# A change to a kernel

A Trainium2 kernel in Tile. Each change is traced through the code before it is run; then its result is given, and at the end why.

## The inputs

From the reference program:

~~~python
kernel_name = 'mk_recurrent_d1_jaxref_r4_d0d26a'
~~~

The reference program's inputs, by name, type and shape:

~~~text
L0_attn_x: float32 [16, 512, 256]
L0_attn_v_w: float32 [256, 256]
L0_attn_v_b: float32 [256]
L0_attn_out_w: float32 [256, 256]
L0_attn_out_b: float32 [256]
L0_attn_qmod_w: float32 [256, 16]
L0_attn_qmod_b: float32 [16]
L0_attn_kmod_w: float32 [256, 16]
L0_attn_kmod_b: float32 [16]
L0_attn_gate_w: float32 [256, 256]
L0_attn_gate_b: float32 [256]
L0_attn_mod_w: float32 [256, 128]
L0_attn_mod_b: float32 [128]
L0_attn_mod_basis: float32 [8, 16, 16]
L0_attn_freqs: float32 [16, 16, 8, 2]
L0_attn_amps: float32 [16, 16, 8]
L0_attn_phases: float32 [16, 16, 8]
L0_attn_cq_w: float32 [256, 128]
L0_attn_ck_w: float32 [256, 128]
L0_attn_ffn_w1: float32 [256, 1024]
L0_attn_ffn_b1: float32 [1024]
L0_attn_ffn_w2: float32 [1024, 256]
L0_attn_ffn_b2: float32 [256]
L0_attn_ln1_g: float32 [256]
L0_attn_ln1_b: float32 [256]
L0_attn_ln2_g: float32 [256]
L0_attn_ln2_b: float32 [256]
L0_ffn_w_gate: float32 [704, 256]
L0_ffn_w_up: float32 [704, 256]
L0_ffn_w_down: float32 [256, 704]
~~~

## The kernel

This version passes the check below. Parts that the changes do not touch are left out, as marked.

~~~python
import math
from contextlib import ExitStack
import numpy as np
import concourse.bass as bass
import concourse.tile as tile
from concourse import mybir
from concourse.masks import make_identity
from concourse._compat import with_exitstack
F32 = mybir.dt.float32
I32 = mybir.dt.int32
F32R = mybir.dt.float32r
AF = mybir.ActivationFunctionType
ALU = mybir.AluOpType
AX = mybir.AxisListType
PSUM = bass.MemoryType.PSUM
DRAM = bass.MemoryType.DRAM
B, S, D = 16, 512, 256
H, M, W, R = 16, 16, 8, 8
HD = D // H
I_FF = 704
D_FF = 4 * D
ALPHA, MIX, STEP_A = 3.0, 0.15, 6.0
P = 128
NT = S // P
NC = D // P
CR = 8
SLOT = 32
VS = HD + 1
KS = 4 * CR + 4
KM = KS + 2
RV = 640
NEG = -1.0e30
LN_EPS = 1e-5
ROUND = 12582912.0
TURN = 6.283185
LEVEL = 6291456.0
EXPONENT = 0x7F800000
UNDER = 1.0 + 2.0**-22
@with_exitstack
def tile_block(ctx: ExitStack, tc: tile.TileContext, a: dict, pos: bass.AP, win: bass.AP, out: bass.AP):
    nc = tc.nc
    in_order = mybir.DependencyInfo(mybir.DependencyClass.NoSync, mybir.DependencyReason.DATA)
    class InOrder:
        def __init__(self, engine, fixed):
            self.engine, self.fixed, self.last = engine, fixed, None
        def follow(self, i):
            if self.fixed:
                if self.last is not None:
                    tc.add_manual_dep(i.ins, self.last.name, in_order, reason="order of an engine")
                self.last = i.ins
            return i
        def __getattr__(self, name):
            op = getattr(self.engine, name)
            return lambda *args, **kw: self.follow(op(*args, **kw))
    pe, dve = InOrder(nc.tensor, True), InOrder(nc.vector, False)
    def row_to_partitions(pool, src, n, name, eng=None):
        t = pool.tile([P, n], F32, name=name, tag=name)
        (eng or nc.sync).dma_start(out=t, in_=src.partition_broadcast(P))
        return t
    keep = ctx.enter_context(tc.tile_pool(name="keep", bufs=1))
    dram = ctx.enter_context(tc.tile_pool(name="scratch", bufs=1, space=DRAM))
    rstd = [keep.tile([P, NT], F32, name=f"rs{b}", tag=f"rs{b}") for b in range(B)]
    nmr = [keep.tile([P, NT], F32, name=f"nmr{b}", tag=f"nmr{b}") for b in range(B)]
    ident = keep.tile([P, P], F32, name="ident", tag="ident")
    make_identity(nc, ident)
    mhalf = keep.tile([P, NT], F32, name="mhalf", tag="mhalf")
    nc.gpsimd.memset(mhalf, -0.5)
    rv = dram.tile([B, H, RV], F32, name="rv", tag="rv")
    sb = ctx.enter_context(tc.tile_pool(name="sb", bufs=1))
    ps_m = ctx.enter_context(tc.tile_pool(name="ps_m", bufs=1, space=PSUM))
    ps_s = ctx.enter_context(tc.tile_pool(name="ps_s", bufs=1, space=PSUM))
    ps_c = ctx.enter_context(tc.tile_pool(name="ps_c", bufs=1, space=PSUM))
    ps = ctx.enter_context(tc.tile_pool(name="ps", bufs=3, space=PSUM))
    def load_x(b, t=None):
        if t is None:
            t = sb.tile([P, NT, D + 2], F32, name=f"x_{b}", tag="x", bufs=2)
        nc.sync.dma_start(out=t[:, :, :D], in_=a["x"][b].rearrange("(t p) d -> p t d", p=P))
        return t
    def statistics(mv, src):
        st = sb.tile([P, nc.vector.BN_STATS_DIM], F32, name="st", tag="st", bufs=2)
        dve.bn_stats(st, src)
        dve.bn_aggr(mv, st)
    def inverse_deviation(rs, var):
        nc.gpsimd.tensor_scalar(rs, var, LN_EPS, None, ALU.add)
        nc.gpsimd.tensor_tensor(rs, rs, mhalf[:, : rs.shape[1]], ALU.pow)
    def statistics_of(b, x):
        for t in range(NT):
            statistics(x[:, t, D : D + 2], x[:, t, :D])
        inverse_deviation(rstd[b], x[:, :, D + 1])
        nc.gpsimd.tensor_scalar(nmr[b], x[:, :, D], -1.0, None, ALU.mult)
        nc.gpsimd.tensor_tensor(nmr[b], nmr[b], rstd[b], ALU.mult)
    def layernorm(src, mean, rs, gain, bias):
        dve.scalar_tensor_tensor(src, src, mean, gain, ALU.subtract, ALU.mult)
        dve.scalar_tensor_tensor(src, src, rs, bias, ALU.mult, ALU.add)
    x_first = load_x(0)
    FR = 2 * 32 + H
    pos_sb = sb.tile([FR, S], F32, name="pos_sb", tag="ct0")
    fr = sb.tile([FR, M * W], F32, name="fr", tag="xqT")
    fr2 = sb.tile([H, M * W, 2], F32, name="fr2", tag="sl", bufs=2)
# ... lines 100 to 105 left out
    wq = keep.tile([P, NC, P], F32, name="wq", tag="wq")
    wk = keep.tile([P, NC, P], F32, name="wk", tag="wk")
    wm = keep.tile([P, NC, 64], F32, name="wm", tag="wm")
    m_bias = keep.tile([64, 1], F32, name="m_bias", tag="m_bias")
    wv = keep.tile([P, NC, D], F32, name="wv", tag="wv")
    wo = keep.tile([P, NC, D], F32, name="wo", tag="wo")
# ... lines 112 to 115 left out
    for at, name in ((0, "qmod"), (32, "kmod")):
# ... lines 117 to 119 left out
    NF = D_FF // P
    w1 = keep.tile([P, NC, D_FF], F32, name="w1", tag="w1")
    w2 = keep.tile([P, NF, D], F32, name="w2", tag="w2")
    fb1 = keep.tile([P, NF], F32, name="fb1", tag="fb1")
    sums = keep.tile([P, P], F32R, name="sums", tag="sums")
    rows = keep.tile([P, 3, D], F32R, name="rows", tag="rows")
    NI = (I_FF + P - 1) // P
    i_rows = [min(P, I_FF - i * P) for i in range(NI)]
    wgT = keep.tile([P, NC, I_FF], F32, name="wgT", tag="wgT")
    wuT = keep.tile([P, NC, I_FF], F32, name="wuT", tag="wuT")
    wdT = keep.tile([P, NI, D], F32, name="wdT", tag="wdT")
    v_aug = [keep.tile([P, NT, H, VS], F32, name=f"va{i}", tag=f"va{i}") for i in range(2)]
    def fp4_stages(dst, src, n, width):
        nb = width // 16
        widest = 2 * D if width <= 2 * D else I_FF
        def temporary(name, columns):
            return sb.tile([P, widest // columns], F32, name=f"{name}{widest}", tag=f"{name}{widest}")[
                :n, : width // columns
            ]
        amax, scale, inv = (temporary(x, 16) for x in ("amax", "scale", "inv"))
        def blocks(t):
            return t.rearrange("p (n k) -> p n k", k=16)
        def per_block(t):
            return t.unsqueeze(2).to_broadcast([n, nb, 16])
        dve.tensor_reduce(amax, blocks(src), AX.X, ALU.max, apply_absolute_value=True)
        dve.tensor_scalar(inv, amax, UNDER / 6.0, UNDER * 1e-12, ALU.mult, ALU.max)
        dve.reciprocal(inv, inv)
        nc.gpsimd.tensor_tensor(blocks(dst), blocks(src), per_block(inv), ALU.mult)
        nc.gpsimd.tensor_scalar(scale, amax, 1.0 / 6.0, 1e-12, ALU.mult, ALU.max)
        yield
        m = sb.tile([P, I_FF], F32, name="m", tag="m")[:n, :width]
        dve.tensor_scalar(m.bitcast(I32), dst.bitcast(I32), EXPONENT, None, ALU.bitwise_and)
        dve.tensor_scalar(m, m, 1.0, LEVEL, ALU.max, ALU.mult)
        yield
        dve.tensor_tensor(dst, dst, m, ALU.add)
        yield
        dve.tensor_tensor(dst, dst, m, ALU.subtract)
        nc.gpsimd.tensor_tensor(blocks(dst), blocks(dst), per_block(scale), ALU.mult)
    def fp4(dst, src, n, width):
        for _ in fp4_stages(dst, src, n, width):
            pass
    def bank(name):
        return ps.tile([P, 512], F32, name=name, tag="mm")
    mm = pe.matmul
    def turn(dst, src, one=ident):
        pe.transpose(dst, src, one)
    mask = sb.tile([P, S], F32, name="mask", tag="mask")
# ... lines 167 to 171 left out
    q_d = [dram.tile([H, KS, S], F32, name=f"q_d{i}", tag=f"q_d{i}") for i in range(2)]
    k_d = [dram.tile([H, KM, S], F32, name=f"k_d{i}", tag=f"k_d{i}") for i in range(2)]
    units = sb.tile([2 * H, S], F32, name="units", tag="junk")
# ... lines 175 to 177 left out
        for image, at in ((q_d[i], own + 2), (k_d[i], own), (k_d[i], own + 4)):
            nc.sync.dma_start(out=image[:, at : at + 2, :], in_=units)
    cp = ps_c.tile([P, S], F32, name="cp", tag="cp")
    dve.memset(cp, 0.0)
    xns, vas, gates = {}, {}, {}
    later = []
    def caught_up():
        while later:
            later.pop(0)()
    SHARED = (((0, 0),), ((1, 0), (3, 384)), ((2, 0),))
    def biased(acc, i, lhs, rhs):
        mm(acc, sums, rows[:, i, :], start=True, stop=False)
        for c in range(len(lhs)):
            mm(acc, lhs[c], rhs[c], start=False, stop=(c == len(lhs) - 1))
    def project(b, x):
        xn = sb.tile([P, NT, D], F32, name=f"xn_{b}", tag="xn", bufs=3)
        xns[b] = xn
        for t in range(NT):
            nc.scalar.activation(
                xn[:, t, :], x[:, t, :D], AF.Identity, bias=nmr[b][:, t : t + 1], scale=rstd[b][:, t : t + 1]
            )
        xnT = sb.tile([P, NC, S], F32, name=f"xnT_{b}", tag="xnT")
        for c in range(NC):
            tp = bank(f"xtp_{b}_{c}")
            for t in range(NT):
                turn(tp[:, t * P : (t + 1) * P], xn[:, t, c * P : (c + 1) * P])
            if b == 0:
                nc.scalar.activation(xnT[:, c, :], tp, AF.Copy, accum_out=pooled_first[:, c : c + 1])
            else:
                nc.scalar.copy(xnT[:, c, :], tp)
            yield 0.43
        def halves(name, tag):
            return tuple(
                sb.tile([P, S], F32R, name=f"{name}_{half}_{b}", tag=t, bufs=n)
                for half, t, n in (("hi", "hi", 2), ("lo", tag, 1))
            )
        def split(acc, hi, lo, flip, scale, bias, places):
            step = slice(None, None, -1) if flip else slice(None)
            if bias is None:
                nc.scalar.activation(hi[:, step], acc, AF.Copy, scale=scale)
                op, by = ALU.mult, scale
            else:
                nc.scalar.activation(hi[:, step], acc, AF.Identity, bias=bias)
                op, by = ALU.add, bias
            def rest():
                dve.scalar_tensor_tensor(lo[:, step], acc, by, hi[:, step].bitcast(F32), op, ALU.subtract)
                for half, to in zip((hi, lo), places):
                    for place in to:
                        nc.sync.dma_start(out=place, in_=half.bitcast(F32))
            later.append(rest)
        def projected(w, n):
            acc = bank(f"qk_{b}_{w.name}")
            for c in range(NC):
                mm(acc[:n], w[:, c, :], xnT[:, c, :], start=(c == 0), stop=(c == NC - 1))
            return acc
        qi, ki = q_d[b % 2], k_d[b % 2]
        def content(image, *which):
            return [image[:, CR * i : CR * (i + 1), :] for i in which]
        acc = projected(wq, P)
        split(acc, *halves("q", "hT" if b > 1 else "lo"), True, MIX / math.sqrt(8.0), None, (content(qi, 0, 1), content(qi, 2, 3)))
        yield 1.71
        acc = projected(wk, P)
        split(acc, *halves("k", "lo"), False, 1.0, None, (content(ki, 0, 2), content(ki, 1, 3)))
        yield 1.71
        acc = projected(wm, 64)
        hi, lo = halves("m", "hT" if b > 1 else "lo")
        for p0, image, at, flip in ((0, qi, own, True), (32, ki, own + 2, False)):
# ... lines 245 to 247 left out
        va = v_aug[b % 2]
        vas[b] = va
        for t in range(NT):
            vp = bank(f"vp_{b}_{t}")
            biased(
                vp[:, :D], 0, [xnT[:, c, t * P : (t + 1) * P] for c in range(NC)], [wv[:, c, :] for c in range(NC)]
            )
            nc.scalar.copy(va[:, t, :, 0:HD], vp[:, :D].rearrange("p (h d) -> p h d", d=HD))
            yield 0.96
    def operands(b, g):
        qs, ks = [], []
        for pair in range(2):
            qT = sb.tile([P, S], F32R, name=f"qT_{b}_{g}_{pair}", tag="qT", bufs=4)
            kT = sb.tile([P, S], F32R, name=f"kT_{b}_{g}_{pair}", tag="kT", bufs=4)
            for i in range(2):
                h = 4 * g + 2 * pair + i
                nc.sync.dma_start(out=qT[64 * i : 64 * i + KS, :].bitcast(F32), in_=q_d[b % 2][h])
                nc.sync.dma_start(out=kT[64 * i : 64 * i + KM, :].bitcast(F32), in_=k_d[b % 2][h])
            qs.append(qT)
            ks.append(kT)
        mx = sb.tile([P, 4, NT], F32, name=f"mx_{b}_{g}", tag="mx", bufs=2)
        return qs, ks, mx
    def maxima(b, g, ops, step, pair):
        qs, ks, mx = ops
        acc = ps_m.tile([P, 2, S], F32, name=f"ms_{b}_{g}_{pair}_{step}", tag="ms")
        for t, at in SHARED[step]:
# ... lines 274 to 284 left out
        for t, at in SHARED[step]:
            n = S - t * P
            for i in range(2):
                junk = sb.tile([P, S], F32, name=f"junk_{b}_{g}_{pair}_{i}_{t}", tag="junk")
# ... lines 289 to 292 left out
    def subtracted(b, g, ops):
        qs, ks, mx = ops
        n = 4 * NT
        mp = bank(f"mp_{b}_{g}")
        turn(mp[:n, :P], mx.rearrange("p h t -> p (h t)"))
        hi = sb.tile([n, P], F32R, name=f"mhi_{b}_{g}", tag="mhi")
        lo = sb.tile([n, P], F32R, name=f"mlo_{b}_{g}", tag="mlo")
        nc.scalar.activation(hi, mp[:n, :P], AF.Copy, scale=-1.0)
        dve.scalar_tensor_tensor(lo, mp[:n, :P], -1.0, hi.bitcast(F32), ALU.mult, ALU.subtract)
        for pair in range(2):
            for i, half in enumerate((hi, lo)):
                nc.sync.dma_start(
                    out=qs[pair][KS + i :: 64, :].bitcast(F32).rearrange("h (t p) -> h t p", p=P),
                    in_=half[2 * pair * NT : 2 * (pair + 1) * NT, :].bitcast(F32),
                )
    def table_of(b, g):
        table = sb.tile([P, 4, S], F32, name=f"table_{b}_{g}", tag="table", bufs=2)
        line = rv[b, 4 * g, :]
        nc.sync.dma_start(out=table, in_=bass.AP(line.tensor, line.offset, [[1, P], [RV, 4], [1, S]]))
        return table
    def weights(b, g, ops, table, where, step, pair):
        qs, ks, mx = ops
        width = sum(S - j * P for j, at in SHARED[step])
        if pair == 0:
            pr = sb.tile([P, 4, width], F32, name=f"pr_{b}_{g}_{step}", tag=f"pr{step}", bufs=2 if step == 0 else 1)
# ... lines 318 to 320 left out
        pr = where[NT + step]
        acc = ps_s.tile([P, 2, S], F32, name=f"ws_{b}_{g}_{pair}_{step}", tag="ws")
        for j, at in SHARED[step]:
            n = S - j * P
            for i in range(2):
                p0 = 64 * i
                mm(
# ... lines 328 to 330 left out
                    start=True,
                    stop=True,
                    skip_group_check=True,
                )
        nc.scalar.activation(pr[:, 2 * pair : 2 * pair + 2, :], acc[:, :, :width], AF.Exp)
        mine = slice(2 * pair, 2 * pair + 2)
        for j, at in SHARED[step]:
            part = where[j][:, mine, :]
            nc.gpsimd.tensor_tensor(part, part, table[:, mine, j * P :], ALU.mult)
    def context(b, g, where):
        for j in range(NT):
            n = S - j * P
            for i in range(4):
                mm(
                    cp[SLOT * i : SLOT * i + VS, :n],
                    vas[b][:, j, 4 * g + i, :],
                    where[j][:, i, :],
                    start=(j == 0),
                    stop=(j == NT - 1),
                    skip_group_check=True,
                )
        ct = sb.tile([P, S], F32, name=f"ct_{b}_{g}", tag=f"ct{g}")
        nc.scalar.copy(ct[:, ::-1], cp)
        return ct
    def output(b, h, cts, half, mv):
        cTs = {}
        def normal(t):
            tp = bank(f"ctp_{b}_{t}").rearrange("p (h s) -> p h s", s=SLOT)
            for g in range(H // 4):
                turn(tp[:, 4 * g : 4 * g + 4, :].rearrange("p h s -> p (h s)"), cts[g][:, t * P : (t + 1) * P])
            rinv = sb.tile([P, H], F32, name=f"rinv_{b}_{t}", tag="rinv", bufs=2)
            dve.reciprocal(rinv, tp[:, :, HD])
            cx = sb.tile([P, H, HD], F32, name=f"cx_{b}_{t}", tag="cx", bufs=3)
            dve.tensor_tensor(cx, tp[:, :, 0:HD], rinv.unsqueeze(2).to_broadcast([P, H, HD]), ALU.mult)
            return cx.rearrange("p h d -> p (h d)")
        def turned(t, cx):
            t2 = bank(f"ct2_{b}_{t}")
            for c in range(NC):
                turn(t2[:, c * P : (c + 1) * P], cx[:, c * P : (c + 1) * P])
            cTs[t] = sb.tile([P, D], F32, name=f"cT_{b}_{t}", tag="cx", bufs=3)
            nc.scalar.copy(cTs[t], t2[:, :D])
        def product(t):
            op = bank(f"op_{b}_{t}")
            cT = cTs[t]
            biased(op[:, :D], 1, [cT[:, c * P : (c + 1) * P] for c in range(NC)], [wo[:, c, :] for c in range(NC)])
            later.append(lambda: add(t, op))
        def add(t, op):
            dve.tensor_tensor(h[:, t, :], op[:, :D], h[:, t, :], ALU.add)
            statistics(mv[:, t, :], h[:, t, :])
        first, second = 2 * half, 2 * half + 1
        cx = normal(first)
        yield 0.43
        cx2 = normal(second)
        yield 0.43
        turned(first, cx)
        yield 0.21
        turned(second, cx2)
        yield 0.21
        product(first)
        yield 0.96
        product(second)
        yield 0.96
    def normalised(b, h, half, mv):
        rs = sb.tile([P, 2], F32, name=f"rs1_{b}_{half}", tag="rs1")
        inverse_deviation(rs, mv[:, 2 * half : 2 * half + 2, 1])
        for i in range(2):
            t = 2 * half + i
            layernorm(h[:, t, :], mv[:, t, 0:1], rs[:, i : i + 1], g1, b1)
            yield
    def turned_h(b, h, half):
        hT = sb.tile([P, NC, 2 * P], F32, name=f"hT_{b}_{half}", tag="hT")
        tp = bank(f"htp_{b}_{half}")
        for c in range(NC):
            for t in range(2):
                turn(tp[:, (2 * c + t) * P : (2 * c + t + 1) * P], h[:, 2 * half + t, c * P : (c + 1) * P])
        nc.scalar.copy(hT.rearrange("p c t -> p (c t)"), tp)
        return hT
    def expand(b, half, hT):
        acts = []
        for f in range(NF):
            fp = bank(f"f1_{b}_{half}_{f}")
            for c in range(NC):
                mm(fp[:, : 2 * P], w1[:, c, f * P : (f + 1) * P], hT[:, c, :], start=(c == 0), stop=(c == NC - 1))
            act = sb.tile([P, 2 * P], F32, name=f"act_{b}_{half}_{f}", tag="act", bufs=NF + 2)
            nc.scalar.activation(act, fp[:, : 2 * P], AF.Gelu, bias=fb1[:, f : f + 1])
            acts.append(act)
        return acts
    def contract(b, h, half, acts, mv):
        def add(t, f2):
            dve.tensor_tensor(h[:, t, :], f2[:, :D], h[:, t, :], ALU.add)
            statistics(mv[:, t, :], h[:, t, :])
        for t in range(2 * half, 2 * half + 2):
            f2 = bank(f"f2_{b}_{t}")
            at = (t % 2) * P
            mm(f2[:, :D], sums, rows[:, 2, :], start=True, stop=False)
            for f in range(NF):
                mm(f2[:, :D], acts[f][:, at : at + P], w2[:, f, :], start=False, stop=(f == NF - 1))
                if f == NF - 1:
                    later.append(lambda t=t, f2=f2: add(t, f2))
                if f % 2:
                    yield 0.88
    def finish(b, h, half, mv, gated):
        for i in range(2):
            t = 2 * half + i
            rs = sb.tile([P, 1], F32, name=f"rs2_{b}_{t}", tag="rs2", bufs=2)
            inverse_deviation(rs, mv[:, t, 1:2])
            layernorm(h[:, t, :], mv[:, t, 0:1], rs, g2, b2)
            xr = sb.tile([P, D], F32, name=f"xr_{b}_{t}", tag="xr", bufs=1)
# ... lines 439 to 444 left out
    HI = I_FF // 2
    def quantised(b, t, count):
        xq = sb.tile([P, 2, D], F32, name=f"xq_{b}_{t}", tag="xq", bufs=2)
        src = xns[b][:, t : t + count, :].rearrange("p t d -> p (t d)")
        return xq, fp4_stages(xq.rearrange("p t d -> p (t d)")[:, : count * D], src, P, count * D)
    def turned_x(b, t, xq):
        xq = xq[:, t % 2, :]
        tp = bank(f"xqtp_{b}_{t}")
        for c in range(NC):
            turn(tp[:, c * P : (c + 1) * P], xq[:, c * P : (c + 1) * P])
        xqT = sb.tile([P, D], F32, name=f"xqT_{b}_{t}", tag="xqT")
        nc.scalar.copy(xqT, tp[:, :D])
        return xqT
    def hidden(b, t, xqT):
        hid = sb.tile([P, I_FF], F32, name=f"hid_{b}_{t}", tag="hid", bufs=2)
        def halves():
            for s in range(2):
                cut = slice(s * HI, (s + 1) * HI)
                if s == 1:
                    both = ps_s.tile([P, 2, S], F32, name=f"gu_{b}_{t}", tag="ws")
                    gp, up = both[:, 0, :], both[:, 1, :]
                else:
                    gp, up = bank(f"gp_{b}_{t}"), bank(f"up_{b}_{t}")
                for wT, acc in ((wgT, gp), (wuT, up)):
                    for c in range(NC):
                        mm(
                            acc[:, :HI],
                            xqT[:, c * P : (c + 1) * P],
                            wT[:, c, cut],
                            start=(c == 0),
                            stop=(c == NC - 1),
                        )
                sl = sb.tile([P, HI], F32, name=f"sl_{b}_{t}_{s}", tag="sl", bufs=2)
                nc.scalar.activation(sl, gp[:, :HI], AF.Silu)
                dve.tensor_tensor(hid[:, cut], up[:, :HI], sl, ALU.mult)
                yield
        return hid, halves(), fp4_stages(hid, hid, P, I_FF)
    def turned_hidden(b, t, hq):
        hqT = sb.tile([P, NI, P], F32, name=f"hqT_{b}_{t}", tag="hqT")
        for first, count in ((0, 4), (4, 2)):
            tp = bank(f"hqtp_{b}_{t}_{first}")
            for i in range(count):
                n = i_rows[first + i]
                turn(tp[:n, i * P : (i + 1) * P], hq[:, (first + i) * P : (first + i) * P + n])
            full = sum(i_rows[first + i] == P for i in range(count))
            nc.scalar.copy(hqT[:, first : first + full, :].rearrange("p i t -> p (i t)"), tp[:, : full * P])
            if full < count:
                n = i_rows[first + full]
                nc.scalar.copy(hqT[:n, first + full, :], tp[:n, full * P : (full + 1) * P])
        return hqT
    def gate(b, t, hqT):
        dp = bank(f"dp_{b}_{t}")
        for i in range(NI):
            n = i_rows[i]
            mm(dp[:, :D], hqT[:n, i, :], wdT[:n, i, :], start=(i == 0), stop=(i == NI - 1))
        nc.scalar.activation(gates[b][:, t, :], dp[:, :D], AF.Silu)
    class Work:
        def __init__(self, pieces):
            self.pieces, self.left = pieces, 0.0
        def spend(self, budget):
            self.left += budget
            while self.left > 0.0:
                cost = next(self.pieces, None)
                if cost is None:
                    break
                self.left -= cost
    def take(pieces, count):
        for _ in range(count):
            yield next(pieces)
    amps_rows = sb.tile([H, M * W], F32, name="amps_rows", tag="mhi")
    nc.scalar.dma_start(out=amps_rows, in_=a["amps"].rearrange("h m w -> h (m w)"))
    def early(n, name):
        return sb.tile([P, D], F32, name=name, tag="act", bufs=NF + 2)[:n]
# ... lines 518 to 520 left out
    mb = sb.tile([P, 1], F32, name="mb", tag="mb")
    basis = sb.tile([P, M], F32, name="basis", tag="basis")
    window = sb.tile([P, S], F32, name="window", tag="hT")
    zeros = sb.tile([P, 2, RV - S], F32, name="zeros", tag="mlo")
# ... lines 525 to 527 left out
    plain = sb.tile([1, 3, D], F32, name="plain", tag="pr1")
    low = sb.tile([1, 3, D], F32R, name="low", tag="hqT")
# ... lines 530 to 534 left out
    nc.scalar.copy(rows[0:1], plain)
    dve.tensor_tensor(low, plain, rows[0:1].bitcast(F32), ALU.subtract)
    nc.sync.dma_start(out=rows[1:2].bitcast(F32), in_=low.bitcast(F32))
    for t in v_aug:
        nc.gpsimd.memset(t, 1.0)
    pooled_first = sb.tile([P, NC], F32, name="pooled_first", tag="pooled_first")
    x_second = load_x(1)
    def raw_weights(name, parts):
        t = sb.tile([P, I_FF], F32, name=name, tag="hid", bufs=2)
        for to, cut, src in parts:
            nc.sync.dma_start(out=t[to, cut], in_=src)
        return t
    every = slice(0, P)
    def gate_and_up_weights():
        last, half = 5 * P, I_FF - 5 * P
        both = ((a["w_gate"], wgT), (a["w_up"], wuT))
        turning = None
        for i in range(6):
            if i < 4:
                (src, wT), first = both[i % 2], i // 2 * 2
                parts = [(every, slice(k * D, (k + 1) * D), src[(first + k) * P : (first + k + 1) * P, :]) for k in range(2)]
                places = [(wT[:, :, first * P : (first + 2) * P], 0, 2 * P)]
            elif i == 4:
                parts = [(every, slice(k * D, (k + 1) * D), both[k][0][last - P : last, :]) for k in range(2)]
                places = [(both[k][1][:, :, last - P : last], k * P, P) for k in range(2)]
            else:
                parts = [(slice(k * half, (k + 1) * half), slice(0, D), both[k][0][last:, :]) for k in range(2)]
                places = [(both[k][1][:, :, last:], k * half, half) for k in range(2)]
            width = D if i == 5 else 2 * D
            raw = raw_weights(f"raw_{i}", parts)
            fp4(raw[:, :width], raw[:, :width], P, width)
            if turning is not None:
                turn_weights(*turning)
            turning = (i, raw, width, places)
            yield 0.43
        turn_weights(*turning)
        yield 0.2
    def turn_weights(i, raw, width, places):
        tp = bank(f"wtp_{i}")
        rows_ = width // NC
        for k in range(width // D):
            for c in range(NC):
                turn(tp[:, c * rows_ + k * P : c * rows_ + (k + 1) * P], raw[:, k * D + c * P : k * D + (c + 1) * P])
        for to, at, n in places:
            nc.scalar.copy(to, tp[:, :width].rearrange("p (c n) -> p c n", c=NC)[:, :, at : at + n])
# ... lines 580 to 582 left out
    for _ in take(beginning, 5):
        caught_up()
    ops = operands(0, 0)
    def banded(name, free, pattern, base, width):
        t = sb.tile([P] + free, F32, name=name, tag=name)
        nc.gpsimd.memset(t, 1.0)
        nc.gpsimd.affine_select(
            out=t, in_=t, pattern=pattern, compare_op=ALU.is_ge, fill=0.0, base=base, channel_multiplier=1
        )
        nc.gpsimd.affine_select(
            out=t, in_=t, pattern=[[-k, n] for k, n in pattern], compare_op=ALU.is_ge, fill=0.0,
            base=width - 1 - base, channel_multiplier=-1,
        )
        return t
# ... lines 597 to 608 left out
    own_rows = sb.tile([FR, H], F32, name="own_rows", tag="mdT")
    dve.memset(own_rows, 0.0)
    for c in range(3):
        at = slice(32 * c, 32 * c + H)
        nc.scalar.copy(own_rows[at, :], ident[at, at])
        if c < 2:
            nc.scalar.copy(fr[at, :], fr2[:, :, c])
    nc.scalar.activation(pos_sb, pos_sb, AF.Copy, scale=1.0 / (2.0 * math.pi))
    frs = sb.tile([FR, H, M * W], F32, name="frs", tag="pr0", bufs=2)
# ... lines 618 to 622 left out
    amp = sb.tile([P, H, 2 * M], F32, name="amp", tag="junk")
# ... lines 624 to 633 left out
    def gate_tables(first, n, pT):
        md = bank(f"md_{first}")
        for c in range(NC):
            mm(md[:, :n], mw[:, c, :], pT[:, c, :], start=(c == 0), stop=(c == NC - 1))
        yield 0.5
        mdT = sb.tile([P, B], F32, name=f"mdT_{first}", tag="mdT")
        dve.tensor_scalar(mdT[:, :n], md[:, :n], mb, None, ALU.add)
        gp = bank(f"gl_{first}")
        for c in range(NC):
            mm(gp[:n, : H * M], pT[:, c, :], gw[c], start=(c == 0), stop=False)
        mm(gp[:n, : H * M], mdT[:, :n], mod.rearrange("p h m -> p (h m)"), start=False, stop=True)
        flat = early(n, f"gl_{first}")
        gl = flat.rearrange("b (h m) -> b h m", m=M)
        dve.tensor_tensor(flat, gp[:n, : H * M], gb[:n], ALU.add)
        mx = sb.tile([B, H], F32, name=f"gmx_{first}", tag="gmx")[:n]
        dve.tensor_reduce(mx, gl, AX.X, ALU.max)
        dve.tensor_tensor(gl, gl, mx.unsqueeze(2).to_broadcast([n, H, M]), ALU.subtract)
        nc.scalar.activation(gl, gl, AF.Exp)
        sm = sb.tile([B, H], F32, name=f"gsm_{first}", tag="gsm")[:n]
        dve.tensor_reduce(sm, gl, AX.X, ALU.add)
        dve.reciprocal(sm, sm)
        dve.tensor_tensor(gl, gl, sm.unsqueeze(2).to_broadcast([n, H, M]), ALU.mult)
        yield 0.6
        gT = bank(f"gT_{first}")
        for c in range(2):
            turn(gT[:, c * B : c * B + n], flat[:, c * P : (c + 1) * P], ident[:n, :n])
        yield 0.2
        own = early(P, f"own_{first}").rearrange("p (c n) -> p c n", c=2)
        dens = sb.tile([P, 2, S], F32, name=f"dens_{first}", tag="table", bufs=2)
        rows_ = H // 2 * n
        for c in range(2):
            mine = own[:, c, :rows_]
            dve.tensor_tensor(
                mine.rearrange("p (h b) -> p h b", b=n),
                gT[:, c * B : c * B + n].unsqueeze(1).to_broadcast([P, H // 2, n]),
                of_head.unsqueeze(2).to_broadcast([P, H // 2, n]),
                ALU.mult,
            )
            kn = bank(f"kern_{first}_{c}")
            mm(kn[:rows_], mine, kernels[:, c, :], start=True, stop=True)
            nc.scalar.activation(dens[:rows_, c, :], kn[:rows_], AF.Sigmoid, scale=STEP_A)
            dve.scalar_tensor_tensor(
                dens[:rows_, c, :], dens[:rows_, c, :], ALPHA, window[:rows_], ALU.mult, ALU.mult
            )
        nc.scalar.activation(dens[:rows_], dens[:rows_], AF.Exp)
        for c in range(2):
            nc.sync.dma_start(
                out=rv[first : first + n, c * H // 2 : (c + 1) * H // 2, 0:S].rearrange("b h u -> h b u"),
                in_=dens[:rows_, c, :],
            )
    pT_first = sb.tile([P, NC, 1], F32, name="pT_first", tag="pT_first")
    dve.tensor_scalar(pT_first[:, :, 0], pooled_first, 1.0 / S, None, ALU.mult)
    kernels = sb.tile([P, 2, S], F32, name="kernels", tag="gated", bufs=2)
# ... lines 687 to 689 left out
    rests = {}
    for k in range(H // 2 + 1):
        if k < H // 2:
            pool, tag = ((ps_m, "ms"), (ps_s, "ws"))[k % 2]
            arg = pool.tile([P, 2, S], F32, name=f"arg{k}", tag=tag)
            for e in range(2):
                mm(arg[:, e, :], frs[:, 2 * k + e, :], pos_sb, start=True, stop=True)
            rests[k] = sb.tile([P, 2, S], F32, name=f"rest{k}", tag="table", bufs=2)
# ... lines 698 to 703 left out
        if k > 0:
            k -= 1
            tag, bufs = (("pr1", 1), ("gated", 2))[k % 2]
            sines = sb.tile([P, 2, S], F32, name=f"sines{k}", tag=tag, bufs=bufs)
            nc.scalar.activation(sines, rests[k], AF.Sin, scale=-TURN)
# ... lines 709 to 714 left out
            if k % 4 == 3:
                nc.scalar.copy(kernels[:, k // 4, :], acc)
    for _ in tables:
# ... lines 718 to 723 left out
    for _ in stages:
        pass
    def down_weights():
        for c in range(NC):
# ... lines 728 to 731 left out
            for first, count in ((0, 4), (4, 2)):
                tp = bank(f"wtp_d{c}_{first}")
                for i in range(count):
                    n = i_rows[first + i]
                    turn(tp[:n, i * P : (i + 1) * P], raw[:, (first + i) * P : (first + i) * P + n])
                full = sum(i_rows[first + i] == P for i in range(count))
                cols = slice(c * P, (c + 1) * P)
                nc.scalar.copy(
                    wdT[:, first : first + full, cols], tp[:, : full * P].rearrange("p (i n) -> p i n", n=P)
                )
                if full < count:
                    n = i_rows[first + full]
                    nc.scalar.copy(wdT[:n, first + full, cols], tp[:n, full * P : (full + 1) * P])
            yield 1.3
    nc.scalar.dma_start(out=fb1, in_=a["ffn_b1"].rearrange("(c p) -> p c", p=P))
    g1 = row_to_partitions(keep, a["ln1_g"], D, "g1")
    b1 = row_to_partitions(keep, a["ln1_b"], D, "b1")
# ... lines 749 to 753 left out
    def read(b):
        statistics_of(b, seconds[b])
        spread[b] = sb.tile([P, NT, B - 1], F32, name=f"spread_{b}", tag="spread", bufs=6)
        nc.gpsimd.memset(spread[b], 0.0)
        nc.gpsimd.tensor_copy(spread[b][:, :, b - 1], rstd[b])
    def pool_of(b):
        acc = bank(f"pooled_{b}")[: B - 1]
        for t in range(NT):
            mm(acc[:, : D + 1], spread[b][:, t, :], seconds[b][:, t, : D + 1], start=(t == 0), stop=(t == NT - 1))
        shift = sb.tile([B, 1], F32, name=f"shift_{b}", tag="shift")[: B - 1]
        nc.scalar.copy(shift, acc[:, D : D + 1])
        if b == 1:
            dve.tensor_scalar(pooled, acc[:, :D], shift, None, ALU.subtract)
        else:
            dve.scalar_tensor_tensor(pooled, acc[:, :D], shift, pooled, ALU.subtract, ALU.add)
    def load_ahead(b):
        place = None
        if b % 4 > 1:
            place = (w1, w2)[b % 2].rearrange("p c n -> p (c n)")[:, : NT * (D + 2)]
            place = place.rearrange("p (t d) -> p t d", t=NT)
        seconds[b] = load_x(b, place)
    def means(first, last):
        for b in range(first, last + 1):
            if b + 2 < B:
                read(b + 2)
            pool_of(b)
            if b + 4 < B:
                load_ahead(b + 4)
            yield 1.8
    def gates_of_rest():
        tp = bank("pooled_tp")
        for c in range(NC):
            turn(tp[:, c * B : c * B + B - 1], pooled[:, c * P : (c + 1) * P], ident[: B - 1, : B - 1])
        pT = sb.tile([P, NC, B - 1], F32, name="pT", tag="pT")
        nc.scalar.activation(
            pT, tp[:, : NC * B].rearrange("p (c b) -> p c b", b=B)[:, :, : B - 1], AF.Copy, scale=1.0 / S
        )
        yield from gate_tables(1, B - 1, pT)
# ... lines 792 to 796 left out
    STEPS = 4 * B
    BURSTS = 6
    waiting, hq, cts, turned_hs, acts, coming, mv = None, None, [], {}, {}, None, None
    xqs = {0: xq}
    stages = iter(())
    dve.fixed = True
    for s in range(STEPS + NT):
        b, g = divmod(s, H // 4)
        old = b - 1
        attends, has_old = s < STEPS, b > 0
        following = divmod(s + 1, H // 4) if s + 1 < STEPS else None
        if waiting is not None:
            cts.append(context(*waiting))
            waiting = None
        down = None
        def pieces():
            nonlocal coming, mv, down
            if g == 0:
                if b + 1 < B:
                    coming = project(b + 1, x_second if b == 0 else load_x(b + 1))
                    if not has_old:
                        yield from take(coming, 2)
                if has_old:
                    mv = sb.tile([P, NT, 2], F32, name=f"mv1_{old}", tag="mv1")
                    leaving = output(old, xns[old], cts[:4], 0, mv)
                    yield from take(leaving, 4)
                    if b + 1 < B:
                        yield from take(coming, 2)
                    yield from leaving
                    if not attends:
                        yield from output(old, xns[old], cts[:4], 1, mv)
                else:
                    yield from gate_and_up
                    yield from take(coming, 2)
                    yield from down_weights()
            elif g == 1:
                if has_old and attends:
                    leaving = output(old, xns[old], cts[:4], 1, mv)
                    yield from take(leaving, 1)
                    if b + 1 < B:
                        yield from take(coming, 1)
                    yield from take(leaving, 2)
                    if b + 1 < B:
                        yield from take(coming, 1)
                    yield from leaving
                if b + 1 < B:
                    yield from take(coming, 1 if has_old else 3)
                if has_old:
                    turned_hs[0] = turned_h(old, xns[old], 0)
                    yield 0.43
                else:
                    yield from means(1, 5)
            elif has_old:
                if g == 2:
                    mv = sb.tile([P, NT, 2], F32, name=f"mv2_{old}", tag="mv2")
                    if b + 1 < B:
                        yield from coming
                down = contract(old, xns[old], g - 2, acts[g - 2], mv)
                yield from take(down, NF // 2) if g == 3 and attends else down
                if g == 2:
                    turned_hs[1] = turned_h(old, xns[old], 1)
                    yield 0.43
            else:
                if g == 2:
                    yield from coming
                yield from means(5 * g - 4, 5 * g)
                if g == 3:
                    yield from gates_of_rest()
        if attends and g == 0:
            gates[b] = sb.tile([P, NT, D], F32, name=f"gated_{b}", tag="gated", bufs=2)
        work = Work(pieces())
        budget = (4.1 if has_old else 7.5, 6.4, 10.0, 3.6 if has_old else 7.1)[g] / BURSTS
        if attends:
# ... lines 870 to 872 left out
            for i in range(BURSTS):
# ... lines 874 to 877 left out
                work.spend(budget)
            waiting = (b, g, where)
        for _ in work.pieces:
            caught_up()
# ... lines 882 to 929 left out
        pair = {1: (b, 2), 2: (b + 1, 0)}.get(g)
# ... lines 931 to 934 left out
        for _ in stages:
            pass
        for _ in norms:
            pass
_ATTN = [
# ... lines 940 to 943 left out
_INS = {f"L0_attn_{n}": n for n in _ATTN} | {f"L0_ffn_{n}": n for n in ("w_gate", "w_up", "w_down")}
def _shape_constants():
    d = np.arange(S - 1, -1, -1).astype(np.float32)
    p1 = d / np.float32(S)
    p2 = np.sign(d) * np.sqrt(d + np.float32(1e-6)) / np.float32(math.sqrt(S))
    pos = np.stack([p1, p2, np.ones_like(d)]).astype(np.float32)
    win = np.exp(-(d**2) / np.float32(2.0 * (S / 4.0) ** 2)).astype(np.float32)
    return pos, win
def kernel(**inputs):
# ... lines 953 to 956 left out
    def add(name, value):
        value = np.ascontiguousarray(value)
        arrays[f"in_{name}_dram"] = value
        return nc.dram_tensor(
            f"in_{name}_dram", value.shape, mybir.dt.from_np(value.dtype), kind="ExternalInput"
        ).ap()
# ... lines 963 to 965 left out
    out = nc.dram_tensor("out_0_dram", (B, S, D), F32, kind="ExternalOutput").ap()
# ... lines 967 to 971 left out
~~~

## The check

Each version is built for the chip and then run in the instruction-level simulator with its race detector on. The run must end, and the outputs must be finite and agree with the reference within bounds. A version can fail by a data race, a semaphore race, a deadlock, NaN or inf, wrong values, a read of memory that it has not written, or a refusal by the build. The simulator fills memory that was never written with NaN and refuses most reads of bytes that still belong to an earlier tile. Tile gives a tile its slot at its first write; tiles of one tag take their slots in the order in which the code first writes them, while other ready work may be reordered; a deadlock over slots is found when the kernel is built.

## Change 1, to the kernel above

~~~diff
--- before.py
+++ after.py
@@ -52,7 +52,7 @@
         def __getattr__(self, name):
             op = getattr(self.engine, name)
             return lambda *args, **kw: self.follow(op(*args, **kw))
-    pe, dve = InOrder(nc.tensor, True), InOrder(nc.vector, False)
+    pe, dve, act = InOrder(nc.tensor, True), InOrder(nc.vector, False), InOrder(nc.scalar, False)
     def row_to_partitions(pool, src, n, name, eng=None):
         t = pool.tile([P, n], F32, name=name, tag=name)
         (eng or nc.sync).dma_start(out=t, in_=src.partition_broadcast(P))
@@ -193,7 +193,7 @@
         xn = sb.tile([P, NT, D], F32, name=f"xn_{b}", tag="xn", bufs=3)
         xns[b] = xn
         for t in range(NT):
-            nc.scalar.activation(
+            act.activation(
                 xn[:, t, :], x[:, t, :D], AF.Identity, bias=nmr[b][:, t : t + 1], scale=rstd[b][:, t : t + 1]
             )
         xnT = sb.tile([P, NC, S], F32, name=f"xnT_{b}", tag="xnT")
@@ -202,9 +202,9 @@
             for t in range(NT):
                 turn(tp[:, t * P : (t + 1) * P], xn[:, t, c * P : (c + 1) * P])
             if b == 0:
-                nc.scalar.activation(xnT[:, c, :], tp, AF.Copy, accum_out=pooled_first[:, c : c + 1])
+                act.activation(xnT[:, c, :], tp, AF.Copy, accum_out=pooled_first[:, c : c + 1])
             else:
-                nc.scalar.copy(xnT[:, c, :], tp)
+                act.copy(xnT[:, c, :], tp)
             yield 0.43
         def halves(name, tag):
             return tuple(
@@ -214,10 +214,10 @@
         def split(acc, hi, lo, flip, scale, bias, places):
             step = slice(None, None, -1) if flip else slice(None)
             if bias is None:
-                nc.scalar.activation(hi[:, step], acc, AF.Copy, scale=scale)
+                act.activation(hi[:, step], acc, AF.Copy, scale=scale)
                 op, by = ALU.mult, scale
             else:
-                nc.scalar.activation(hi[:, step], acc, AF.Identity, bias=bias)
+                act.activation(hi[:, step], acc, AF.Identity, bias=bias)
                 op, by = ALU.add, bias
             def rest():
                 dve.scalar_tensor_tensor(lo[:, step], acc, by, hi[:, step].bitcast(F32), op, ALU.subtract)
@@ -252,7 +252,7 @@
             biased(
                 vp[:, :D], 0, [xnT[:, c, t * P : (t + 1) * P] for c in range(NC)], [wv[:, c, :] for c in range(NC)]
             )
-            nc.scalar.copy(va[:, t, :, 0:HD], vp[:, :D].rearrange("p (h d) -> p h d", d=HD))
+            act.copy(va[:, t, :, 0:HD], vp[:, :D].rearrange("p (h d) -> p h d", d=HD))
             yield 0.96
     def operands(b, g):
         qs, ks = [], []
@@ -297,7 +297,7 @@
         turn(mp[:n, :P], mx.rearrange("p h t -> p (h t)"))
         hi = sb.tile([n, P], F32R, name=f"mhi_{b}_{g}", tag="mhi")
         lo = sb.tile([n, P], F32R, name=f"mlo_{b}_{g}", tag="mlo")
-        nc.scalar.activation(hi, mp[:n, :P], AF.Copy, scale=-1.0)
+        act.activation(hi, mp[:n, :P], AF.Copy, scale=-1.0)
         dve.scalar_tensor_tensor(lo, mp[:n, :P], -1.0, hi.bitcast(F32), ALU.mult, ALU.subtract)
         for pair in range(2):
             for i, half in enumerate((hi, lo)):
@@ -332,7 +332,7 @@
                     stop=True,
                     skip_group_check=True,
                 )
-        nc.scalar.activation(pr[:, 2 * pair : 2 * pair + 2, :], acc[:, :, :width], AF.Exp)
+        act.activation(pr[:, 2 * pair : 2 * pair + 2, :], acc[:, :, :width], AF.Exp)
         mine = slice(2 * pair, 2 * pair + 2)
         for j, at in SHARED[step]:
             part = where[j][:, mine, :]
@@ -349,9 +349,10 @@
                     stop=(j == NT - 1),
                     skip_group_check=True,
                 )
+    def kept(b, g):
         ct = sb.tile([P, S], F32, name=f"ct_{b}_{g}", tag=f"ct{g}")
-        nc.scalar.copy(ct[:, ::-1], cp)
-        return ct
+        act.copy(ct[:, ::-1], cp)
+        cts.append(ct)
     def output(b, h, cts, half, mv):
         cTs = {}
         def normal(t):
@@ -368,7 +369,7 @@
             for c in range(NC):
                 turn(t2[:, c * P : (c + 1) * P], cx[:, c * P : (c + 1) * P])
             cTs[t] = sb.tile([P, D], F32, name=f"cT_{b}_{t}", tag="cx", bufs=3)
-            nc.scalar.copy(cTs[t], t2[:, :D])
+            act.copy(cTs[t], t2[:, :D])
         def product(t):
             op = bank(f"op_{b}_{t}")
             cT = cTs[t]
@@ -403,7 +404,7 @@
         for c in range(NC):
             for t in range(2):
                 turn(tp[:, (2 * c + t) * P : (2 * c + t + 1) * P], h[:, 2 * half + t, c * P : (c + 1) * P])
-        nc.scalar.copy(hT.rearrange("p c t -> p (c t)"), tp)
+        act.copy(hT.rearrange("p c t -> p (c t)"), tp)
         return hT
     def expand(b, half, hT):
         acts = []
@@ -411,9 +412,8 @@
             fp = bank(f"f1_{b}_{half}_{f}")
             for c in range(NC):
                 mm(fp[:, : 2 * P], w1[:, c, f * P : (f + 1) * P], hT[:, c, :], start=(c == 0), stop=(c == NC - 1))
-            act = sb.tile([P, 2 * P], F32, name=f"act_{b}_{half}_{f}", tag="act", bufs=NF + 2)
-            nc.scalar.activation(act, fp[:, : 2 * P], AF.Gelu, bias=fb1[:, f : f + 1])
-            acts.append(act)
+            acts.append(sb.tile([P, 2 * P], F32, name=f"act_{b}_{half}_{f}", tag="act", bufs=NF + 2))
+            act.activation(acts[f], fp[:, : 2 * P], AF.Gelu, bias=fb1[:, f : f + 1])
         return acts
     def contract(b, h, half, acts, mv):
         def add(t, f2):
@@ -453,7 +453,7 @@
         for c in range(NC):
             turn(tp[:, c * P : (c + 1) * P], xq[:, c * P : (c + 1) * P])
         xqT = sb.tile([P, D], F32, name=f"xqT_{b}_{t}", tag="xqT")
-        nc.scalar.copy(xqT, tp[:, :D])
+        act.copy(xqT, tp[:, :D])
         return xqT
     def hidden(b, t, xqT):
         hid = sb.tile([P, I_FF], F32, name=f"hid_{b}_{t}", tag="hid", bufs=2)
@@ -475,7 +475,7 @@
                             stop=(c == NC - 1),
                         )
                 sl = sb.tile([P, HI], F32, name=f"sl_{b}_{t}_{s}", tag="sl", bufs=2)
-                nc.scalar.activation(sl, gp[:, :HI], AF.Silu)
+                act.activation(sl, gp[:, :HI], AF.Silu)
                 dve.tensor_tensor(hid[:, cut], up[:, :HI], sl, ALU.mult)
                 yield
         return hid, halves(), fp4_stages(hid, hid, P, I_FF)
@@ -487,17 +487,17 @@
                 n = i_rows[first + i]
                 turn(tp[:n, i * P : (i + 1) * P], hq[:, (first + i) * P : (first + i) * P + n])
             full = sum(i_rows[first + i] == P for i in range(count))
-            nc.scalar.copy(hqT[:, first : first + full, :].rearrange("p i t -> p (i t)"), tp[:, : full * P])
+            act.copy(hqT[:, first : first + full, :].rearrange("p i t -> p (i t)"), tp[:, : full * P])
             if full < count:
                 n = i_rows[first + full]
-                nc.scalar.copy(hqT[:n, first + full, :], tp[:n, full * P : (full + 1) * P])
+                act.copy(hqT[:n, first + full, :], tp[:n, full * P : (full + 1) * P])
         return hqT
     def gate(b, t, hqT):
         dp = bank(f"dp_{b}_{t}")
         for i in range(NI):
             n = i_rows[i]
             mm(dp[:, :D], hqT[:n, i, :], wdT[:n, i, :], start=(i == 0), stop=(i == NI - 1))
-        nc.scalar.activation(gates[b][:, t, :], dp[:, :D], AF.Silu)
+        act.activation(gates[b][:, t, :], dp[:, :D], AF.Silu)
     class Work:
         def __init__(self, pieces):
             self.pieces, self.left = pieces, 0.0
@@ -532,7 +532,7 @@
     dve.memset(rows.bitcast(F32), 0.0)
     dve.memset(sums.bitcast(F32), 1.0)
     statistics_of(0, x_first)
-    nc.scalar.copy(rows[0:1], plain)
+    act.copy(rows[0:1], plain)
     dve.tensor_tensor(low, plain, rows[0:1].bitcast(F32), ALU.subtract)
     nc.sync.dma_start(out=rows[1:2].bitcast(F32), in_=low.bitcast(F32))
     for t in v_aug:
@@ -576,7 +576,7 @@
             for c in range(NC):
                 turn(tp[:, c * rows_ + k * P : c * rows_ + (k + 1) * P], raw[:, k * D + c * P : k * D + (c + 1) * P])
         for to, at, n in places:
-            nc.scalar.copy(to, tp[:, :width].rearrange("p (c n) -> p c n", c=NC)[:, :, at : at + n])
+            act.copy(to, tp[:, :width].rearrange("p (c n) -> p c n", c=NC)[:, :, at : at + n])
     gate_and_up = gate_and_up_weights()
     next(gate_and_up)
     beginning = project(0, x_first)
@@ -610,10 +610,10 @@
     dve.memset(own_rows, 0.0)
     for c in range(3):
         at = slice(32 * c, 32 * c + H)
-        nc.scalar.copy(own_rows[at, :], ident[at, at])
+        act.copy(own_rows[at, :], ident[at, at])
         if c < 2:
-            nc.scalar.copy(fr[at, :], fr2[:, :, c])
-    nc.scalar.activation(pos_sb, pos_sb, AF.Copy, scale=1.0 / (2.0 * math.pi))
+            act.copy(fr[at, :], fr2[:, :, c])
+    act.activation(pos_sb, pos_sb, AF.Copy, scale=1.0 / (2.0 * math.pi))
     frs = sb.tile([FR, H, M * W], F32, name="frs", tag="pr0", bufs=2)
     dve.tensor_tensor(
         frs, fr.unsqueeze(1).to_broadcast([FR, H, M * W]), own_rows.unsqueeze(2).to_broadcast([FR, H, M * W]), ALU.mult
@@ -648,7 +648,7 @@
         mx = sb.tile([B, H], F32, name=f"gmx_{first}", tag="gmx")[:n]
         dve.tensor_reduce(mx, gl, AX.X, ALU.max)
         dve.tensor_tensor(gl, gl, mx.unsqueeze(2).to_broadcast([n, H, M]), ALU.subtract)
-        nc.scalar.activation(gl, gl, AF.Exp)
+        act.activation(gl, gl, AF.Exp)
         sm = sb.tile([B, H], F32, name=f"gsm_{first}", tag="gsm")[:n]
         dve.tensor_reduce(sm, gl, AX.X, ALU.add)
         dve.reciprocal(sm, sm)
@@ -671,11 +671,11 @@
             )
             kn = bank(f"kern_{first}_{c}")
             mm(kn[:rows_], mine, kernels[:, c, :], start=True, stop=True)
-            nc.scalar.activation(dens[:rows_, c, :], kn[:rows_], AF.Sigmoid, scale=STEP_A)
+            act.activation(dens[:rows_, c, :], kn[:rows_], AF.Sigmoid, scale=STEP_A)
             dve.scalar_tensor_tensor(
                 dens[:rows_, c, :], dens[:rows_, c, :], ALPHA, window[:rows_], ALU.mult, ALU.mult
             )
-        nc.scalar.activation(dens[:rows_], dens[:rows_], AF.Exp)
+        act.activation(dens[:rows_], dens[:rows_], AF.Exp)
         for c in range(2):
             nc.sync.dma_start(
                 out=rv[first : first + n, c * H // 2 : (c + 1) * H // 2, 0:S].rearrange("b h u -> h b u"),
@@ -705,7 +705,7 @@
             k -= 1
             tag, bufs = (("pr1", 1), ("gated", 2))[k % 2]
             sines = sb.tile([P, 2, S], F32, name=f"sines{k}", tag=tag, bufs=bufs)
-            nc.scalar.activation(sines, rests[k], AF.Sin, scale=-TURN)
+            act.activation(sines, rests[k], AF.Sin, scale=-TURN)
             acc, row = kps[k // 4], 2 * M * (k % 4)
             for e in range(2):
                 mm(
@@ -713,7 +713,7 @@
                     start=(e == 0), stop=(e == 1), skip_group_check=True,
                 )
             if k % 4 == 3:
-                nc.scalar.copy(kernels[:, k // 4, :], acc)
+                act.copy(kernels[:, k // 4, :], acc)
     for _ in tables:
         pass
     for i in range(6):
@@ -736,12 +736,12 @@
                     turn(tp[:n, i * P : (i + 1) * P], raw[:, (first + i) * P : (first + i) * P + n])
                 full = sum(i_rows[first + i] == P for i in range(count))
                 cols = slice(c * P, (c + 1) * P)
-                nc.scalar.copy(
+                act.copy(
                     wdT[:, first : first + full, cols], tp[:, : full * P].rearrange("p (i n) -> p i n", n=P)
                 )
                 if full < count:
                     n = i_rows[first + full]
-                    nc.scalar.copy(wdT[:n, first + full, cols], tp[:n, full * P : (full + 1) * P])
+                    act.copy(wdT[:n, first + full, cols], tp[:n, full * P : (full + 1) * P])
             yield 1.3
     nc.scalar.dma_start(out=fb1, in_=a["ffn_b1"].rearrange("(c p) -> p c", p=P))
     g1 = row_to_partitions(keep, a["ln1_g"], D, "g1")
@@ -761,7 +761,7 @@
         for t in range(NT):
             mm(acc[:, : D + 1], spread[b][:, t, :], seconds[b][:, t, : D + 1], start=(t == 0), stop=(t == NT - 1))
         shift = sb.tile([B, 1], F32, name=f"shift_{b}", tag="shift")[: B - 1]
-        nc.scalar.copy(shift, acc[:, D : D + 1])
+        act.copy(shift, acc[:, D : D + 1])
         if b == 1:
             dve.tensor_scalar(pooled, acc[:, :D], shift, None, ALU.subtract)
         else:
@@ -785,7 +785,7 @@
         for c in range(NC):
             turn(tp[:, c * B : c * B + B - 1], pooled[:, c * P : (c + 1) * P], ident[: B - 1, : B - 1])
         pT = sb.tile([P, NC, B - 1], F32, name="pT", tag="pT")
-        nc.scalar.activation(
+        act.activation(
             pT, tp[:, : NC * B].rearrange("p (c b) -> p c b", b=B)[:, :, : B - 1], AF.Copy, scale=1.0 / S
         )
         yield from gate_tables(1, B - 1, pT)
@@ -799,14 +799,16 @@
     waiting, hq, cts, turned_hs, acts, coming, mv = None, None, [], {}, {}, None, None
     xqs = {0: xq}
     stages = iter(())
-    dve.fixed = True
+    dve.fixed = act.fixed = True
     for s in range(STEPS + NT):
         b, g = divmod(s, H // 4)
         old = b - 1
         attends, has_old = s < STEPS, b > 0
         following = divmod(s + 1, H // 4) if s + 1 < STEPS else None
         if waiting is not None:
-            cts.append(context(*waiting))
+            context(*waiting)
+            if g != 1 or b == 0 or not attends:
+                kept(*waiting[:2])
             waiting = None
         down = None
         def pieces():
@@ -832,10 +834,11 @@
             elif g == 1:
                 if has_old and attends:
                     leaving = output(old, xns[old], cts[:4], 1, mv)
-                    yield from take(leaving, 1)
+                    yield from take(leaving, 2)
+                    kept(b, 0)
                     if b + 1 < B:
                         yield from take(coming, 1)
-                    yield from take(leaving, 2)
+                    yield from take(leaving, 1)
                     if b + 1 < B:
                         yield from take(coming, 1)
                     yield from leaving
~~~

### Trace

1. The hunks in order.
   - `act = InOrder(nc.scalar, False)` is added beside `pe` and `dve`.
   - `project`, `split`: ScalarE writes to `xn`, `xnT`, `hi`, `va` go through `act`.
   - `subtracted`, `weights`: writes to `mhi` and `pr*` likewise.
   - `context` loses its copy. New `kept(b, g)` writes tag `ct{g}` from the one PSUM tile `cp` and appends to `cts`.
   - `output`, `turned_h`, `expand`: tags `cx`, `hT`, `act`. The local name `act` in `expand` goes away.
   - `turned_x`, `hidden`, `turned_hidden`, `gate`: tags `xqT`, `sl`, `hqT`, `gated`.
   - Setup copies, `gate_tables`, `kernels`, `wdT`, `shift`, `pT`: same operands.
   - `act.fixed = True` before the main loop.
   - Main loop: `kept` follows `context`, except at g == 1 with b > 0 and attending. There `pieces` does `take(leaving, 2)`, `kept(b, 0)`, coming 1, leaving 1, coming 1.

2. Names. Is `act` shadowed anywhere it is called? The old `act = sb.tile(...)` in `expand` would have made it local. It is now `acts.append(sb.tile(...))` then `act.activation(acts[f], ...)`, and since `acts = []` starts empty, index f is the tile just appended. `kept` reads `cts` as a closure variable of `tile_block`, bound before the loop. `pieces` only reads `cts`. Names resolve.

3. What the wrapper adds. `follow` gives each fixed instruction a NoSync edge from the previous one on that engine. Before the loop `fixed` is false and `last` stays None for VectorE and ScalarE, so their setup is unconstrained. In the loop PE, VectorE and ScalarE are all held to code order. Data edges also point forward in code order. A cycle therefore needs a backward edge: a ScalarE first write whose slot is freed only by a reader written later in the code. Each ScalarE-first tag needs that test.

4. `ct0`, the obvious candidate. With the old placement at s = 5 (b=1, g=1), the copy into `ct_1_0` would need the slot of `ct_0_0`, whose last readers are the PE transposes of `output(0, ..., 1)`, written later. Does the new placement clear them? `take(leaving, 2)` runs `normal(2)` and then `normal(3)`. Each reads `cts[g][:, t*P:...]` for all four tiles, and nothing else in `output` reads `cts`. `kept(1, 0)` runs on the next resume, after both. All readers precede the write.
   - s = 6: `kept(1, 1)` at the top needs `ct_0_1` freed; its readers were written in s = 5.
   - s = 8: `kept(1, 3)` likewise.
   - s = 1: b == 0, immediate; tag `ct0` last held `pos_sb`, read by the setup matmuls.
   - s = 61 (b=15, g=1): `attends` holds, so the deferred route. s = 64 has `waiting` = (15, 3) and g = 0, immediate. At s = 65 `waiting` is None.

   The immediate condition and `has_old and attends` under `g == 1` are exact complements, so each context is kept once.

5. `cp` is one persistent tile. Can `context(b, 1)` overwrite it before `kept(b, 0)` reads it? `for _ in work.pieces` drains the generator in step g == 1, so the copy is written in the code before the next `context`, and Tile tracks the read before the write. No other printed line in between writes `cp`. The deferred copy reads the right sums.

6. List order of `cts`. `output(old, xns[old], cts[:4], 1, mv)` takes its slice when called, before `kept` appends. The new tile becomes element 4, as before. The trimming of `cts` is in left-out lines; a trim after the drain of g == 1 sees the same list as before.

7. Reordered pieces in g == 1. Before: leaving 1, coming 1, leaving 2, coming 1. Now 2, 1, 1, 1; totals stay 3 and 2. `cx` has 3 slots: cx(first), cx(second), cT(first), then cT(second) wants the slot of cx(first), read by `turned(first)` already. `rinv` has 2 slots, each read at once. A spend adds 6.4/6 = 1.07, so `left` is at most 1.07 when the m piece costs 1.71, and spending stops there. The `caught_up` of the bursts is in left-out lines; the drain loop shows one per piece. The ring is no tighter than before.

8. `hi`, 2 slots: does m's hi on ScalarE wait for q's `rest` still in `later`? The q and k pieces cost 1.71 each and are resumed before step g == 1, with a `caught_up` after each. In s = 1, `take(coming, 3)` has the same costs. So neither q's nor k's `rest` is still in `later` when m's hi is written.

9. `hT`, 1 slot: `turned_h(old, ..., 0)` follows the m piece, whose lines and cost are partly left out. Its half-1 copy needs `expand(old, 0)` written in step g == 1; that call is left out. Nothing printed puts a reader behind the copy.

10. Longer-lived tags.
    - `xn`, 3 slots: `xn_{b+1}` at (b, 0) needs `xn_{b-2}`, whose batch ends in step (b-1, 3), with `for _ in norms` draining there. `finish` calls are left out.
    - `xnT`: readers are the previous `project`, drained at g == 2.
    - `pr1`, `pr2`, 1 slot: read by `context`, written at the top of the step, before the next exp. `pr0` has 2.
    - `act`, 10 slots: step g == 2 drains `contract` of half 0; half 1's remainder and the `expand` calls are left out.
    - `gated`, 2 slots: `kernels` is read until `gates_of_rest` at (0, 3). `gates[0]` follows `sines7` in the other slot, and `gates[1]` is created at s = 4, after that.
    - `table`, 2 slots: `dens_1`, first written by ScalarE at (0, 3), follows table(0, 2), already read. table(1, 0) reads the `rv` rows that `dens_1` supplies, so it belongs later.
    - `window` on `hT`: read at (0, 3), and `b > 1` keeps batch 1's splits on `lo`.
    - `mhi`, `mlo`, `sl`, `shift`: consumed within their own function.

11. Operands. Every `act` call has the previous source, destination and function, so PSUM access legality and values stay. Data waits are generated by Tile from accesses as before, and the added edges carry no semaphore. No byte of space is added.

12. Weighing. No certain fault was found. The riskiest new access is the fixed-order copy into `ct0`, closed by `yield from take(leaving, 2)` before `kept(b, 0)`. The remaining risk is a slot deadlock at build through the left-out placement of `expand`, `finish` and `caught_up`. The forecast is a pass.

Verdict before the run: it passes the check (chance of passing: 80 in 100).

### Result

The version passed the check.

## Why change 1 passed

A near version deadlocked:

~~~text
DeadlockException: Deadlock detected!
Tile xr_0_1_2896 (needed by I-2897, InstDMACopy from kernel.py::438) is waiting for a slot of tag 'xr' of pool 'sb' (bufs=1); all of that tag's slots are held by xr_0_0_2886.
Tile x_5_5618 (needed by I-5619, InstDMACopy from kernel.py::77) is waiting for a slot of tag 'x' of pool 'sb' (bufs=2); all of that tag's slots are held by x_3_3274, x_4_4446.
Tile ct_1_0_2359 (needed by I-2360, InstTensorCopy from kernel.py::54) is waiting for a slot of tag 'ct0' of pool 'sb' (bufs=1); all of that tag's slots are held by ct_0_0_1002.
[cut]
~~~

From that version to this one:

~~~diff
--- before.py
+++ after.py
@@ -350,7 +350,8 @@
                     skip_group_check=True,
                 )
+    def kept(b, g):
         ct = sb.tile([P, S], F32, name=f"ct_{b}_{g}", tag=f"ct{g}")
         act.copy(ct[:, ::-1], cp)
-        return ct
+        cts.append(ct)
     def output(b, h, cts, half, mv):
         cTs = {}
@@ -806,5 +807,7 @@
         following = divmod(s + 1, H // 4) if s + 1 < STEPS else None
         if waiting is not None:
-            cts.append(context(*waiting))
+            context(*waiting)
+            if g != 1 or b == 0 or not attends:
+                kept(*waiting[:2])
             waiting = None
         down = None
@@ -832,8 +835,9 @@
                 if has_old and attends:
                     leaving = output(old, xns[old], cts[:4], 1, mv)
-                    yield from take(leaving, 1)
+                    yield from take(leaving, 2)
+                    kept(b, 0)
                     if b + 1 < B:
                         yield from take(coming, 1)
-                    yield from take(leaving, 2)
+                    yield from take(leaving, 1)
                     if b + 1 < B:
                         yield from take(coming, 1)
~~~

The riskiest place is the one-slot tag `ct0` once `act.fixed = True` holds ScalarE to code order. The new `act.copy(ct[:, ::-1], cp)` for `ct_1_0` can start only when the PE transposes of `ct_0_0` are done. The last of these sit in `normal(second)` of `output(old, xns[old], cts[:4], 1, mv)`.

The near version copied at the top of the step, before those transposes were written. Its message shows this: `ct_1_0_2359`, needed by I-2360, waits for `ct0`, held by `ct_0_0_1002`. The closing edge is not named. Likely PE, also in fixed order, reaches a matmul written before `normal(second)` that needs a PSUM slot freed by a ScalarE instruction queued behind the copy. The `xr` and `x` waits carry later instruction ids and are likely consequences.

Here `yield from take(leaving, 2)` writes both `normal` calls before `kept(b, 0)`, so every reader of the old tile precedes the copy. The test `g != 1 or b == 0 or not attends` is the complement of the deferred branch, so each context is kept once. `cp` survives because the pieces are drained before the next `context`.

The deciding rule, a fixed engine cannot wait on a slot whose release depends on work behind it, comes from the code's edges and the message.

On a chip. No chip run of this version is shown, and a pass in the simulator leaves that open.

The trace in hindsight. Step 4 decided it, with step 3 giving the test: both `normal` calls precede `kept(1, 0)`. Step 5 closed the risk to `cp`.

Step 8 is false where it says that in s = 1 `take(coming, 3)` has the same costs. At b = 0 the step g == 0 calls `take(coming, 2)` twice, so the two `xnT` pieces and the q and k pieces fall in s = 0, and `take(coming, 3)` in s = 1 resumes the m piece and two `va` pieces. The outcome does not depend on it: the budget in s = 0 is 7.5/6 = 1.25 a spend, below 1.71, so q and k fall in separate spends. Step 3 is too narrow where it says that a cycle needs a ScalarE first write: a PE first write that waits for a reader written later can also close one, once ScalarE is fixed.

Another false statement is in step 10: `mhi`, `mlo`, `sl` "consumed within their own function". Setup tiles share those tags: `amps_rows` under `mhi`, `zeros` under `mlo`, and `fr2` under `sl`, which is read by `act.copy(fr[at, :], fr2[:, :, c])` outside `hidden`. The outcome does not depend on it.

Step 10 also leaves out tag `x`, one of the tags in the near version's message. Steps 6, 7, 8, 9 and 10 lean on left-out lines for the trim of `cts`, `caught_up` in the bursts, `expand` and `finish`. The pass settles the slot-deadlock doubts for this build.

To carry over. When an engine is newly held to code order, check for each tag, with one slot or several and whichever engine writes it first, that every access to the tile whose slot is needed is written before that first write. Generator pieces that hold those readers count only once they have been resumed.
